# A change to a kernel

A Trainium2 kernel in Tile. Each change is traced through the code before it is run; then its result is given, and at the end why.

## The inputs

The reference program's inputs, by name, type and shape:

~~~text
x: float32 [128, 32, 512]
itok_B_78_3631: int32 [128]
L0_cond_log_dt: float32 [32]
L0_cond_C: float32 [32, 64, 2]
L0_cond_log_A_real: float32 [32, 64]
L0_cond_A_imag: float32 [32, 64]
L0_cond_D: float32 [32]
L0_ffn_gate_w: float32 [16, 512]
L0_ffn_bias: float32 [16]
L0_ffn_Wg: float32 [16, 256, 512]
L0_ffn_Wu: float32 [16, 256, 512]
L0_ffn_Wd: float32 [16, 512, 256]
L0_ffn_Sg: float32 [256, 512]
L0_ffn_Su: float32 [256, 512]
L0_ffn_Sd: float32 [512, 256]
~~~

## The kernel

This version passes the check below.

~~~python
import math
from contextlib import ExitStack
import numpy as np
import concourse.bass as bass
import concourse.tile as tile
from concourse import mybir
from concourse.masks import make_identity
from concourse._compat import with_exitstack
F32 = mybir.dt.float32
BF16 = mybir.dt.bfloat16
F16 = mybir.dt.float16
I32 = mybir.dt.int32
AF = mybir.ActivationFunctionType
ALU = mybir.AluOpType
AX = mybir.AxisListType
PSUM = bass.MemoryType.PSUM
SYNC = mybir.DependencyInfo(mybir.DependencyClass.Sync, mybir.DependencyReason.DATA)
P = 128
B, H, L, N = 128, 32, 512, 64
E, TOPK, I = 16, 4, 256
KT = L // P
IT = I // P
HB = 4
NB = H // HB
RB = 2
TB = HB * P
NC2 = H * N // P
PAD = P
YW = L + E
R = 8
SPARE = 16
ONE_HOTS = 32
AHEAD = 4
NT = (B * H * TOPK - E) // P + E
NT_MIN = B * H * TOPK // P
WSZ = 2 * KT * I + IT * L
TWO_PI = 2.0 * math.pi
C1 = 6.28125
C2 = math.floor((TWO_PI - C1) * 2.0**20) / 2.0**20
C3 = TWO_PI - C1 - C2
LN2_1 = 45426.0 / 65536.0
LN2_2 = math.log(2.0) - LN2_1
SERIES = [1.0 / math.factorial(n) for n in range(7, 0, -1)]
LA, LB = 32, 16
ROUND = 1.5 * 2.0**23
@with_exitstack
def ssm_moe_kernel(
    ctx: ExitStack,
    tc: tile.TileContext,
    x: bass.AP,
    x_t: bass.AP,
    length: bass.AP,
    log_dt: bass.AP,
    c_ri: bass.AP,
    log_a: bass.AP,
    a_imag: bass.AP,
    d_skip: bass.AP,
    gate_w: bass.AP,
    bias: bass.AP,
    w_all: bass.AP,
    out: bass.AP,
):
    nc = tc.nc
    WD = 2 * KT * I
    const = ctx.enter_context(tc.tile_pool(name="const", bufs=1))
    big = ctx.enter_context(tc.tile_pool(name="big", bufs=1))
    xp = ctx.enter_context(tc.tile_pool(name="xp", bufs=2))
    fp = ctx.enter_context(tc.tile_pool(name="fp", bufs=2))
    sp = ctx.enter_context(tc.tile_pool(name="sp", bufs=2))
    d1 = ctx.enter_context(tc.tile_pool(name="d1", bufs=1, space=bass.MemoryType.DRAM))
    ps_m = ctx.enter_context(tc.tile_pool(name="ps_m", bufs=2, space=PSUM))
    ps_g = ctx.enter_context(tc.tile_pool(name="ps_g", bufs=2, space=PSUM))
    ps_u = ctx.enter_context(tc.tile_pool(name="ps_u", bufs=2, space=PSUM))
    ps_o = ctx.enter_context(tc.tile_pool(name="ps_o", bufs=2, space=PSUM))
    conv = ctx.enter_context(ExitStack())
    ks1 = conv.enter_context(tc.tile_pool(name="ks1", bufs=1))
    yp = conv.enter_context(tc.tile_pool(name="yp", bufs=2))
    def small(name, shape, src, dtype=F32):
        t = const.tile(shape, dtype, tag=name, name=name)
        nc.sync.dma_start(out=t, in_=src)
        return t
    logs = const.tile([P, 2, NC2], F32, tag="logs", name="logs")
    for j in range(2):
        nc.sync.dma_start(
            out=logs[j * N : (j + 1) * N, 0, :], in_=log_dt[j].partition_broadcast(N)
        )
    nc.sync.dma_start(out=logs[:, 1, :], in_=log_a)
    aim = small("aim", [P, NC2], a_imag)
    cc = small("cc", [P, 2, NC2], c_ri)
    dsk = const.tile([LA, H, LB], F32, tag="dsk", name="dsk")
    nc.gpsimd.memset(dsk, 0.0)
    nc.sync.dma_start(out=dsk[LA - 1 : LA, :, LB - 1], in_=d_skip)
    len_row_i = small("len_row_i", [P, B], length.partition_broadcast(P), I32)
    len_col_i = small("len_col_i", [P, 1], length.unsqueeze(1), I32)
    bias_b = small("bias_b", [P, E], bias.partition_broadcast(P))
    gw = small("gw", [P, KT, E], gate_w)
    store = big.tile([P, 3 * WSZ + KT * H * P], F32, tag="store", name="store")
    yT = store[:, 2 * WSZ : 2 * WSZ + KT * H * P].rearrange(
        "p (n k t) -> p n k t", n=NB, k=KT
    )
    w_sh = store[:, 2 * WSZ + KT * H * P :]
    ring_flat = store[:, : R * WSZ]
    y_rows = d1.tile([B * H, YW], F32, tag="y_rows", name="y_rows")
    y_bh = y_rows.rearrange("(b h) w -> b h w", h=H)
    out_bh = out[: B * H, :].rearrange("(b h) l -> b h l", h=H)
    def load_xt(tb):
        t = xp.tile([P, KT, HB, P], F32, tag="x", name=f"xt{tb}")
        nc.sync.dma_start(out=t, in_=x_t[tb])
        return t
    def load_x(tb, name):
        t = xp.tile([P, HB, L], F32, tag="x", name=f"{name}{tb}")
        nc.sync.dma_start(out=t, in_=x[:, tb * HB : (tb + 1) * HB, :])
        return t
    ident = const.tile([P, P], F32, tag="ident", name="ident")
    make_identity(nc, ident)
    def iota(name, pattern, base, mult=0, shape=None):
        t = const.tile(shape or [P, pattern[0][1]], F32, tag=name, name=name)
        nc.gpsimd.iota(
            t,
            pattern,
            base=base,
            channel_multiplier=mult,
            allow_small_or_imprecise_dtypes=True,
        )
        return t
    lpos = iota("lpos", [[-1, L]], L - 1)
    cpos = iota("cpos", [[1, P]], 0)
    tpos = iota("tpos", [[1, NT]], 0)
    epos = iota("epos", [[1, E]], 0)
    ppos = iota("ppos", [[0, 1]], 0, 1)
    lab = const.tile([P, LA + LB], F32, tag="lab", name="lab")
    for part, n, step in ((lab[:, :LA], LA, LB), (lab[:, LA:], LB, 1)):
        nc.gpsimd.iota(
            part,
            [[-step, n]],
            base=step * (n - 1),
            channel_multiplier=0,
            allow_small_or_imprecise_dtypes=True,
        )
    half_pi = const.tile([P, 1], F32, tag="half_pi", name="half_pi")
    nc.gpsimd.memset(half_pi, math.pi / 2)
    ones = const.tile([P, P], BF16, tag="ones", name="ones")
    nc.gpsimd.memset(ones, 1.0)
    upto = const.tile([E, E], BF16, tag="upto", name="upto")
    nc.gpsimd.memset(upto, 1.0)
    nc.gpsimd.affine_select(
        out=upto,
        in_=upto,
        compare_op=ALU.is_ge,
        fill=0.0,
        base=0,
        pattern=[[1, E]],
        channel_multiplier=-1,
    )
    less = const.tile([E, P], BF16, tag="less", name="less")
    nc.gpsimd.memset(less, -float(KT - 1))
    run_on = const.tile([P, E, H], F32, tag="run_on", name="run_on")
    nc.gpsimd.memset(run_on, 1.0)
    nc.gpsimd.memset(run_on[:, :, 0:1], 0.0)
    run_e = const.tile([P, RB * HB, E], F32, tag="run_e", name="run_e")
    nc.gpsimd.memset(run_e, 1.0)
    nc.gpsimd.memset(run_e[:, :, 0:1], 0.0)
    len_col = const.tile([P, 1], F32, tag="len_col", name="len_col")
    nc.vector.tensor_copy(len_col, len_col_i)
    key_row = const.tile([P, B], F32, tag="key_row", name="key_row")
    nc.vector.tensor_copy(key_row, len_row_i)
    key_col = const.tile([P, 1], F32, tag="key_col", name="key_col")
    for key, raw, own in ((key_row, key_row, cpos), (key_col, len_col, ppos)):
        nc.vector.tensor_scalar(key, raw, 0.0, float(L), ALU.max, ALU.min)
        nc.vector.scalar_tensor_tensor(key, key, float(P), own, ALU.mult, ALU.subtract)
    longer = const.tile([P, B], BF16, tag="longer", name="longer")
    nc.vector.tensor_scalar(longer, key_row, key_col, None, ALU.is_lt)
    reach = const.tile([P, KT], BF16, tag="reach", name="reach")
    nc.vector.memset(reach, 1.0)
    for n in range(1, KT):
        nc.vector.tensor_scalar(
            reach[:, n : n + 1], len_col, float(n * P), None, ALU.is_gt
        )
    within = const.tile([P, L], F32, tag="within", name="within")
    nc.vector.tensor_scalar(within, lpos, len_col, None, ALU.is_lt)
    def ptile(name):
        return const.tile([P, NC2], F32, tag=name, name=name)
    def reduce_angle(r, k):
        nc.vector.tensor_scalar(k, r, 1.0 / TWO_PI, ROUND, ALU.mult, ALU.add)
        nc.vector.tensor_scalar(k, k, ROUND, None, ALU.subtract)
        for part in (C1, C2, C3):
            nc.vector.scalar_tensor_tensor(r, k, -part, r, ALU.mult, ALU.add)
        nc.vector.tensor_scalar(r, r, -math.pi, math.pi, ALU.max, ALU.min)
    def exp_parts(v, q, k, s):
        nc.vector.tensor_scalar(v, v, -87.0, 88.0, ALU.max, ALU.min)
        nc.vector.tensor_scalar(k, v, 1.0 / math.log(2.0), ROUND, ALU.mult, ALU.add)
        nc.vector.tensor_scalar(k, k, ROUND, None, ALU.subtract)
        for part in (LN2_1, LN2_2):
            nc.vector.scalar_tensor_tensor(v, k, -part, v, ALU.mult, ALU.add)
        nc.vector.tensor_scalar(q, v, SERIES[0], None, ALU.mult)
        for c in SERIES[1:]:
            nc.vector.scalar_tensor_tensor(q, q, c, v, ALU.add, ALU.mult)
        nc.vector.tensor_scalar(s, k, 127.0, 2.0**23, ALU.add, ALU.mult)
    def exp_into(dst, v, name):
        shape = list(v.shape)
        k, q = (ks1.tile(shape, F32, tag=f"exp_{t}", name=f"{name}_{t}") for t in "kq")
        s = ks1.tile(shape, I32, tag="exp_s", name=f"{name}_s")
        exp_parts(v, q, k, s)
        nc.vector.scalar_tensor_tensor(dst, q, 1.0, s.bitcast(F32), ALU.add, ALU.mult)
    NX = LA + LB
    CHUNKS = ((0, 2), (2, 4), (6, 4), (10, 6))
    NMAX = max(n for _, n in CHUNKS)
    WMAX = NMAX * NX
    def wide(name, w, dtype=F32, most=WMAX):
        return ks1.tile([P, most], dtype, tag=name, name=f"{name}{w}")[:, :w]
    dn = const.tile([P, 2, NC2], F32, tag="dn", name="dn")
    exp_into(dn.rearrange("p a c -> p (a c)"), logs.rearrange("p a c -> p (a c)"), "dn")
    dt, nar = dn[:, 0, :], dn[:, 1, :]
    dta_r, dta_i = ptile("dta_r"), ptile("dta_i")
    nc.vector.scalar_tensor_tensor(dta_r, nar, -1.0, dt, ALU.mult, ALU.mult)
    nc.vector.tensor_mul(dta_i, aim, dt)
    f_r = ks1.tile([P, NC2, 2, LB], F32, tag="f_r", name="f_r")
    f_i = ks1.tile([P, NC2, 2, LB], F32, tag="f_i", name="f_i")
    nc.gpsimd.memset(f_r, 0.0)
    nc.gpsimd.memset(f_i, 0.0)
    zero = const.tile([2 * NMAX, PAD], F32, tag="zero", name="zero")
    nc.gpsimd.memset(zero, 0.0)
    def waves(c0, n, lead):
        w = lead + n * NX
        v, r, k, q = (wide(t, w) for t in ("wv", "wr", "wk", "wq"))
        s, mag = wide("ws", w, I32), wide("wm", w)
        def pairs(t):
            return t[:, lead:].rearrange("p (c x) -> p c x", x=NX)
        by_l = lab.unsqueeze(1).to_broadcast([P, n, NX])
        nc.vector.tensor_mul(
            pairs(r), by_l, dta_i[:, c0 : c0 + n].unsqueeze(2).to_broadcast([P, n, NX])
        )
        nc.gpsimd.tensor_mul(
            pairs(v), by_l, dta_r[:, c0 : c0 + n].unsqueeze(2).to_broadcast([P, n, NX])
        )
        if lead:
            nc.vector.tensor_copy(r[:, :lead], dta_i)
            nc.vector.tensor_copy(v[:, :lead], dta_r)
        reduce_angle(r, k)
        nc.vector.scalar_tensor_tensor(k, r, -1.0, r, ALU.mult, ALU.max)
        nc.scalar.activation(k, k, AF.Sin, bias=half_pi, scale=-1.0)
        half = None
        if lead:
            half = ptile("half")
            nc.scalar.activation(half, r[:, :lead], AF.Sin, scale=0.5)
        nc.scalar.activation(r, r, AF.Sin)
        exp_parts(v, q, wide("we", w), s)
        s = s.bitcast(F32)
        nc.vector.scalar_tensor_tensor(mag, q, 1.0, s, ALU.add, ALU.mult)
        return tuple(pairs(t) for t in (mag, k, r)), (mag, q, s, r, half)
    first, (mag, q, s, r, half) = waves(*CHUNKS[0], NC2)
    t0, t1, t2, t3 = (ptile(f"t{i}") for i in range(4))
    ex, em1, er, ei = mag[:, :NC2], ptile("em1"), ptile("er"), ptile("ei")
    nc.vector.tensor_mul(t1, q[:, :NC2], s[:, :NC2])
    nc.vector.scalar_tensor_tensor(em1, s[:, :NC2], -1.0, t1, ALU.add, ALU.add)
    nc.vector.tensor_mul(t0, half, half)
    nc.vector.scalar_tensor_tensor(t0, t0, -2.0, ex, ALU.mult, ALU.mult)
    nc.vector.tensor_add(er, t0, em1)
    nc.vector.tensor_mul(ei, ex, r[:, :NC2])
    c_r, c_i = cc[:, 0, :], cc[:, 1, :]
    nr, ni = ptile("nr"), ptile("ni")
    nc.vector.tensor_mul(t0, c_r, er)
    nc.vector.tensor_mul(t1, c_i, ei)
    nc.vector.tensor_sub(nr, t0, t1)
    nc.vector.tensor_mul(t0, c_r, ei)
    nc.vector.tensor_mul(t1, c_i, er)
    nc.vector.tensor_add(ni, t0, t1)
    rd, m0, m1 = ptile("rd"), ptile("m0"), ptile("m1")
    nc.gpsimd.tensor_mul(m0, nar, nar)
    nc.gpsimd.tensor_mul(m1, aim, aim)
    nc.gpsimd.tensor_add(m0, m0, m1)
    nc.vector.reciprocal(rd, m0)
    nc.vector.tensor_mul(t0, ni, aim)
    nc.vector.tensor_mul(t1, nr, nar)
    nc.vector.tensor_sub(t0, t0, t1)
    nc.vector.tensor_mul(t2, ni, nar)
    nc.vector.tensor_mul(t3, nr, aim)
    nc.vector.tensor_add(t2, t2, t3)
    ct_r, ct_i = ptile("ct_r"), ptile("ct_i")
    nc.vector.scalar_tensor_tensor(ct_r, t0, 2.0, rd, ALU.mult, ALU.mult)
    nc.vector.scalar_tensor_tensor(ct_i, t2, 2.0, rd, ALU.mult, ALU.mult)
    kd_of, strip = {}, {}
    def kernels(c0, n, mag, cos, sin):
        cs = slice(c0, c0 + n)
        for j in range(2):
            rows = slice(j * N, (j + 1) * N)
            nc.vector.tensor_mul(f_r[rows, cs, j, :], cos[rows, :, LA:], mag[rows, :, LA:])
            nc.gpsimd.tensor_mul(f_i[rows, cs, j, :], sin[rows, :, LA:], mag[rows, :, LA:])
        shape = [P, n, LA]
        e_r, e_i, g_r, g_i, g_t = (
            wide(t, n * LA, most=NMAX * LA).rearrange("p (c a) -> p c a", a=LA)
            for t in ("ge_r", "ge_i", "gg_r", "gg_i", "gg_t")
        )
        nc.vector.tensor_mul(e_r, cos[:, :, :LA], mag[:, :, :LA])
        nc.gpsimd.tensor_mul(e_i, sin[:, :, :LA], mag[:, :, :LA])
        by_r = ct_r[:, cs].unsqueeze(2).to_broadcast(shape)
        by_i = ct_i[:, cs].unsqueeze(2).to_broadcast(shape)
        nc.vector.tensor_mul(g_r, e_r, by_r)
        nc.gpsimd.tensor_mul(g_t, e_i, by_i)
        nc.vector.tensor_add(g_r, g_r, g_t)
        nc.vector.tensor_mul(g_i, e_r, by_i)
        nc.gpsimd.tensor_mul(e_i, e_i, by_r)
        nc.vector.tensor_sub(g_i, g_i, e_i)
        pk = ps_o.tile([P, n, 2 * LB], F32, tag="o", name=f"pk{c0}")
        for c in range(n):
            for g, f in ((g_r, f_r), (g_i, f_i)):
                nc.tensor.matmul(
                    pk[:LA, c, :],
                    lhsT=g[:, c, :],
                    rhs=f[:, c0 + c, :, :].rearrange("p j b -> p (j b)"),
                    start=(f is f_r),
                    stop=(f is f_i),
                )
        krow = ks1.tile([LA, 2 * NMAX, LB], F32, tag="krow", name=f"krow{c0}")[:, : 2 * n, :]
        nc.vector.tensor_add(
            krow,
            pk[:LA, :, :].rearrange("a c (j b) -> a (c j) b", j=2),
            dsk[:, 2 * c0 : 2 * (c0 + n), :],
        )
        kd = d1.tile([2 * n, L + PAD], F32, tag=f"kd{c0}", name=f"kd{c0}")
        nc.sync.dma_start(out=kd[:, L:], in_=zero[: 2 * n, :])
        nc.sync.dma_start(out=kd[:, :L].rearrange("h (a b) -> a h b", a=LA), in_=krow)
        for h in range(2 * c0, 2 * (c0 + n)):
            kd_of[h] = kd[h - 2 * c0 : h - 2 * c0 + 1, :]
    def kernel_strip(tb):
        s = ks1.tile([P, HB, L], F32, tag="strip", name=f"strip{tb}", bufs=2)
        each = 1 if tb == 0 else HB
        for q in range(0, HB, each):
            kd = kd_of[tb * HB + q]
            nc.sync.dma_start(
                out=s[:, q : q + each, :],
                in_=bass.AP(kd.tensor, kd.offset, [[1, P], [PAD + L, each], [1, L]]),
            )
        strip[tb] = s
    def convolve(tb, q, xt, yb):
        h = tb * HB + q
        py = ps_g.tile([P, L], F32, tag="g", name=f"py{h}")
        for jt in range(KT):
            nc.tensor.matmul(
                py[:, : L - jt * P],
                lhsT=xt[:, jt, q, :],
                rhs=strip[tb][:, q, jt * P :],
                start=(jt == 0),
                stop=(jt == KT - 1),
            )
        nc.vector.tensor_mul(yb[:, q, :L], py, within)
        pt = ps_u.tile([P, KT, P], F32, tag="u", name=f"pt{h}")
        for kt in range(KT):
            nc.tensor.transpose(pt[:, kt, :], yb[:, q, kt * P : (kt + 1) * P], ident)
        nc.scalar.copy(yT[:, tb, :, q * P : (q + 1) * P], pt)
    sel = const.tile([P, E, H], F32, tag="sel", name="sel")
    choice = const.tile([P, H, E], F32, tag="choice", name="choice")
    pgs = {}
    def gates(tb):
        if tb % RB == 0:
            pgs[tb // RB] = ps_o.tile([P, 512], F32, tag="o", name=f"pg{tb}")
        pg = pgs[tb // RB]
        for q in range(HB):
            h = tb * HB + q
            n = h % (RB * HB)
            for lt in range(KT):
                nc.tensor.matmul(
                    pg[:, n * E : (n + 1) * E],
                    lhsT=yT[:, tb, lt, q * P : (q + 1) * P],
                    rhs=gw[:, lt, :],
                    start=(lt == 0),
                    stop=(lt == KT - 1),
                )
    def route(rb):
        nh = RB * HB
        hs = slice(rb * nh, (rb + 1) * nh)
        def stile(name, shape=(nh, E)):
            return sp.tile([P, *shape], F32, tag=name, name=f"{name}{rb}")
        def flat(t):
            return t.rearrange("p h e -> p (h e)")
        def over_e(t):
            return t.to_broadcast([P, nh, E])
        s, neg = stile("s"), stile("neg", (nh * E,))
        nc.vector.tensor_scalar(neg, pgs[rb][:, : nh * E], -1.0, None, ALU.mult)
        exp_into(neg, neg, f"sig{rb}")
        nc.vector.tensor_scalar(neg, neg, 1.0, None, ALU.add)
        nc.vector.reciprocal(flat(s), neg)
        nc.vector.tensor_add(s, s, bias_b.unsqueeze(1).to_broadcast([P, nh, E]))
        top = stile("top", (nh, 8))
        for n in range(nh):
            nc.vector.max(top[:, n, :], s[:, n, :])
        last = top[:, :, TOPK - 1 : TOPK]
        above, same, nth, free = stile("above"), stile("same"), stile("nth"), stile("free", (nh, 1))
        nc.vector.tensor_tensor(above, s, over_e(last), ALU.is_gt)
        nc.vector.tensor_tensor(same, s, over_e(last), ALU.is_equal)
        heads_run = run_e[:, :nh, :]
        nc.vector.tensor_tensor_scan(
            flat(nth), flat(heads_run), flat(same), 0.0, ALU.mult, ALU.add
        )
        nc.vector.tensor_reduce(free[:, :, 0], above, AX.X, ALU.add)
        nc.vector.tensor_scalar(free, free, -1.0, float(TOPK), ALU.mult, ALU.add)
        nc.vector.tensor_tensor(nth, nth, over_e(free), ALU.is_le)
        nc.vector.tensor_mul(same, same, nth)
        nc.vector.tensor_add(above, above, same)
        nc.vector.tensor_copy(sel[:, :, hs].rearrange("p e h -> p h e"), above)
        nc.vector.tensor_tensor_scan(
            flat(nth), flat(heads_run), flat(above), 0.0, ALU.mult, ALU.add
        )
        nc.vector.tensor_mul(choice[:, hs, :], nth, above)
        nc.vector.tensor_mul(s, s, above)
        tot = stile("tot", (nh, 1))
        nc.vector.tensor_reduce(tot[:, :, 0], s, AX.X, ALU.add)
        nc.vector.tensor_scalar(tot, tot, 1e-20, None, ALU.add)
        nc.vector.reciprocal(free, tot)
        cw = stile("cw")
        nc.vector.tensor_mul(cw, s, over_e(free))
        nc.sync.dma_start(out=y_bh[:, hs, L:], in_=cw)
    def shared(tb):
        xb = load_x(tb, "xr")
        z = fp.tile([P, IT, TB], F32, tag="z", name=f"z{tb}")
        for it in range(IT):
            pg = ps_g.tile([P, TB], F32, tag="g", name=f"g{tb}_{it}")
            pu = ps_u.tile([P, TB], F32, tag="u", name=f"u{tb}_{it}")
            for ps, w0 in ((pg, 0), (pu, I)):
                for kt in range(KT):
                    c0 = kt * 2 * I + w0 + it * P
                    nc.tensor.matmul(
                        ps,
                        lhsT=w_sh[:, c0 : c0 + P],
                        rhs=yT[:, tb, kt, :],
                        start=(kt == 0),
                        stop=(kt == KT - 1),
                    )
            sg = fp.tile([P, TB], F32, tag="sg", name=f"sg{tb}_{it}")
            nc.scalar.activation(sg, pg, AF.Silu)
            nc.vector.tensor_mul(z[:, it, :], sg, pu)
        for q in range(HB):
            po = ps_o.tile([P, L], F32, tag="o", name=f"o{tb}_{q}")
            for it in range(IT):
                c0 = WD + it * L
                nc.tensor.matmul(
                    po,
                    lhsT=z[:, it, q * P : (q + 1) * P],
                    rhs=w_sh[:, c0 : c0 + L],
                    start=(it == 0),
                    stop=(it == IT - 1),
                )
            nc.vector.tensor_add(xb[:, q, :], po, xb[:, q, :])
        return nc.sync.dma_start(out=out_bh[:, tb * HB : (tb + 1) * HB, :], in_=xb)
    def ctile(name, shape, dtype=F32):
        return cst.tile(shape, dtype, tag=name, name=name)
    def floor_div(out_, in_, by, n):
        nc.vector.tensor_scalar(
            out_, in_, 1.0 / by, -(by - 1) / (2.0 * by), ALU.mult, ALU.add
        )
        nc.vector.tensor_scalar(out_, out_, ROUND, None, ALU.add)
        nc.vector.tensor_scalar(out_, out_, ROUND, None, ALU.subtract)
    made = {}
    def slots():
        cnt = ctile("cnt", [P, E], BF16)
        cnt_f = ctile("cnt_f", [P, E])
        nc.vector.tensor_reduce(cnt_f, sel, AX.X, ALU.add)
        nc.vector.tensor_copy(cnt, cnt_f)
        yield
        pe = ps_m.tile([E, KT], F32, tag="m", name="pe")
        nc.tensor.matmul(pe, lhsT=cnt, rhs=reach, start=True, stop=True)
        many = ctile("many", [E, KT])
        nc.vector.tensor_copy(many, pe)
        nu, nu_b = ctile("nu", [E, 2]), ctile("nu_b", [E, 2], BF16)
        ntl, used = nu[:, 0:1], nu[:, 1:2]
        nc.vector.tensor_scalar(ntl, many[:, 0:1], float(P - 1), None, ALU.add)
        floor_div(ntl, ntl, P, 1)
        nc.vector.tensor_scalar(used, ntl, 0.0, None, ALU.is_gt)
        nc.vector.tensor_copy(nu_b, nu)
        pt = ps_m.tile([E, 2], F32, tag="m", name="pt_e")
        nc.tensor.matmul(pt, lhsT=upto, rhs=nu_b, start=True, stop=True)
        ends = ctile("ends", [E, 2])
        nc.vector.tensor_copy(ends, pt)
        tend, uend = ends[:, 0:1], ends[:, 1:2]
        tstart = ctile("tstart", [E, 1])
        nc.vector.tensor_sub(tstart, tend, ntl)
        first_slot = ctile("first_slot", [E, E], BF16)
        nc.vector.tensor_scalar(
            first_slot, ident[:E, :E], tstart, float(P), ALU.mult, ALU.mult
        )
        base = ps_m.tile([P, E], F32, tag="m", name="base")
        nc.tensor.matmul(base, lhsT=longer, rhs=cnt, start=True, stop=False)
        nc.tensor.matmul(base, lhsT=ones[:E, :], rhs=first_slot, start=False, stop=True)
        pos = ctile("pos", [P, E, H])
        nc.vector.tensor_tensor_scan(
            pos.rearrange("p e h -> p (e h)"),
            run_on.rearrange("p e h -> p (e h)"),
            sel.rearrange("p e h -> p (e h)"),
            0.0,
            ALU.mult,
            ALU.add,
        )
        nc.vector.tensor_sub(pos, pos, sel)
        nc.vector.tensor_add(pos, pos, base.unsqueeze(2).to_broadcast([P, E, H]))
        slot = ctile("slot", [P, TOPK, H])
        pick = ctile("pick", [P, H, E])
        for k in range(TOPK):
            nc.vector.scalar_tensor_tensor(
                pick, choice, float(k + 1), pos.rearrange("p e h -> p h e"), ALU.is_equal, ALU.mult
            )
            nc.vector.tensor_reduce(slot[:, k, :], pick, AX.X, ALU.add)
        stl, srow = ctile("stl", [P, TOPK, H]), ctile("srow", [P, TOPK, H])
        floor_div(stl, slot, P, TOPK * H)
        nc.vector.scalar_tensor_tensor(srow, stl, -float(P), slot, ALU.mult, ALU.add)
        t_e = tpos[:E, :]
        marks = ctile("marks", [E, KT + 1, NT], BF16)
        upto_n = ctile("upto_n", [E, KT - 1])
        nc.vector.tensor_scalar(
            upto_n, many[:, 1:], 1.0 / P, tstart, ALU.mult, ALU.add
        )
        nc.vector.tensor_scalar(marks[:, 0, :], t_e, tend, None, ALU.is_ge)
        nc.vector.tensor_scalar(marks[:, KT, :], t_e, tstart, None, ALU.is_lt)
        for n in range(1, KT):
            nc.vector.tensor_scalar(
                marks[:, n, :], t_e, upto_n[:, n - 1 : n], None, ALU.is_lt
            )
        used_b = ctile("used_b", [E, P], BF16)
        nc.vector.tensor_scalar(used_b, ones[:E, :], used, None, ALU.mult)
        pr = ps_m.tile([P, 3, NT], F32, tag="m", name="pr")
        nc.tensor.matmul(pr[:, 0, :], lhsT=ones[:E, :], rhs=marks[:, 0, :], start=True, stop=True)
        nc.tensor.matmul(pr[:, 1, :], lhsT=used_b, rhs=marks[:, 0, :], start=True, stop=True)
        for n in range(1, KT):
            nc.tensor.matmul(
                pr[:, 2, :], lhsT=ones[:E, :], rhs=marks[:, n, :], start=(n == 1), stop=False
            )
        nc.tensor.matmul(pr[:, 2, :], lhsT=less, rhs=marks[:, KT, :], start=False, stop=True)
        rows3 = ctile("rows3", [P, 3, NT])
        nc.scalar.copy(rows3, pr)
        num = rows3[:, 1, :]
        ntk = ctile("ntk", [P, NT], I32)
        nc.vector.tensor_scalar(ntk, rows3[:, 2, :], 1.0, None, ALU.add)
        texp = ctile("texp", [P, NT])
        nc.vector.tensor_scalar(texp, rows3[:, 0, :], float(E - 1), None, ALU.min)
        nc.vector.tensor_scalar(
            marks[:, 1, :], num[:E, :], float(R - 1), uend, ALU.add, ALU.is_ge
        )
        nc.vector.tensor_scalar(marks[:, 2, : R - 1], t_e[:, : R - 1], uend, None, ALU.is_ge)
        pl = ps_m.tile([P, 2, NT], F32, tag="m", name="pl")
        nc.tensor.matmul(pl[:, 0, :], lhsT=ones[:E, :], rhs=marks[:, 1, :], start=True, stop=True)
        nc.tensor.matmul(
            pl[:, 1, : R - 1], lhsT=ones[:E, :], rhs=marks[:, 2, : R - 1], start=True, stop=True
        )
        lexp, lexp0 = ctile("lexp", [1, NT], I32), ctile("lexp0", [1, R - 1], I32)
        nc.vector.tensor_scalar(lexp, pl[:1, 0, :], float(E - 1), None, ALU.min)
        nc.vector.tensor_scalar(lexp0, pl[:1, 1, : R - 1], float(E - 1), None, ALU.min)
        def trow(name, dtype=F32):
            return ctile(name, [1, NT], dtype)
        def mod_r(dst, src, add):
            nc.vector.tensor_scalar(
                dst, src, 1.0 / R, add / R - (R - 1) / (2.0 * R), ALU.mult, ALU.add
            )
            nc.vector.tensor_scalar(dst, dst, ROUND, None, ALU.add)
            nc.vector.tensor_scalar(dst, dst, ROUND, -float(R), ALU.subtract, ALU.mult)
            nc.vector.scalar_tensor_tensor(dst, src, float(add), dst, ALU.add, ALU.add)
        place, first = trow("place"), trow("first")
        woff, loff, load = trow("woff", I32), trow("loff", I32), trow("load", I32)
        mod_r(place, num[:1, :], 0)
        nc.vector.tensor_scalar(woff, place, float(WSZ), None, ALU.mult)
        mod_r(place, num[:1, :], R - 1)
        nc.vector.tensor_scalar(loff, place, float(WSZ), None, ALU.mult)
        nc.vector.memset(first, 1.0)
        nc.vector.tensor_tensor(first[:, 1:], num[:1, 1:], num[:1, : NT - 1], ALU.is_gt)
        nc.vector.scalar_tensor_tensor(
            load, pl[:1, 0, :], float(E), first, ALU.is_lt, ALU.mult
        )
        fresh = trow("fresh", I32)
        nc.vector.tensor_copy(fresh, first)
        full = trow("full", I32)
        nc.vector.tensor_scalar(full, rows3[:1, 0, :], float(E), None, ALU.is_lt)
        made.update(
            texp=texp, woff=woff, load=load, loff=loff, lexp=lexp, lexp0=lexp0, ntk=ntk, fresh=fresh, full=full
        )
        yield
        HALF = B * H // 2
        tok = ctile("tok", [P, H])
        nc.gpsimd.iota(
            tok,
            [[1, H]],
            base=-HALF,
            channel_multiplier=H,
            allow_small_or_imprecise_dtypes=True,
        )
        nc.vector.scalar_tensor_tensor(tok, tok, 0.0, tok, ALU.is_ge, ALU.add)
        cpos_h, tpos_h = ctile("cpos_h", [P, P], F16), ctile("tpos_h", [P, NT], F16)
        nc.vector.tensor_copy(cpos_h, cpos)
        nc.vector.tensor_copy(tpos_h, tpos)
        pa = ps_m.tile([P, NT], F32, tag="m", name="pa")
        n = 0
        for h in range(H):
            for k in range(TOPK):
                rows = sp.tile([P, P], F16, tag="rows", name=f"rows{h}_{k}", bufs=4)
                cols = sp.tile([P, NT], F16, tag="cols", name=f"cols{h}_{k}", bufs=4)
                nc.vector.tensor_scalar(
                    rows, cpos_h, srow[:, k, h : h + 1], None, ALU.is_equal
                )
                nc.vector.tensor_scalar(
                    cols,
                    tpos_h,
                    stl[:, k, h : h + 1],
                    tok[:, h : h + 1],
                    ALU.is_equal,
                    ALU.mult,
                )
                nc.tensor.matmul(
                    pa, lhsT=rows, rhs=cols, start=(n == 0), stop=(n == H * TOPK - 1)
                )
                n += 1
                if n % ONE_HOTS == 0 and n < H * TOPK:
                    yield
        empty, row, late = ctile("empty", [P, NT]), ctile("row", [P, NT]), ctile("late", [P, NT])
        get, put = ctile("get", [P, NT], I32), ctile("put", [P, NT], I32)
        nc.vector.tensor_scalar(empty, pa, 0.0, None, ALU.is_equal)
        nc.vector.tensor_scalar(late, pa, 0.0, None, ALU.is_gt)
        nc.vector.scalar_tensor_tensor(row, pa, float(HALF), late, ALU.add, ALU.subtract)
        nc.vector.tensor_copy(get, row)
        spare = ctile("spare", [P, SPARE, SPARE])
        nc.gpsimd.iota(
            spare,
            [[0, SPARE], [P, SPARE]],
            base=B * H - HALF,
            channel_multiplier=1,
            allow_small_or_imprecise_dtypes=True,
        )
        nc.vector.tensor_mul(empty, empty, spare.rearrange("p a b -> p (a b)")[:, :NT])
        nc.vector.tensor_add(put, empty, row)
        made.update(get=get, put=put)
        yield
    kernels(*CHUNKS[0], *first)
    kernel_strip(0)
    xb = load_xt(0)
    nc.sync.dma_start(out=w_sh, in_=w_all[E])
    later = list(CHUNKS[1:])
    for tb in range(NB):
        yb = yp.tile([P, HB, L], F32, tag="yb", name=f"yb{tb}")
        x_next = load_xt(tb + 1) if tb + 1 < NB else None
        for q in range(HB):
            convolve(tb, q, xb, yb)
        nc.sync.dma_start(out=y_bh[:, tb * HB : (tb + 1) * HB, :L], in_=yb)
        if later:
            c0, n = later.pop(0)
            kernels(c0, n, *waves(c0, n, 0)[0])
        if tb + 1 < NB:
            kernel_strip(tb + 1)
        gates(tb)
        if tb % RB == RB - 1:
            route(tb // RB)
        xb = x_next
    conv.close()
    cst = ctx.enter_context(tc.tile_pool(name="cst", bufs=1))
    gp = ctx.enter_context(tc.tile_pool(name="gp", bufs=2))
    def dep(of, on, why):
        tc.add_manual_dep(of.ins, on.ins.name, SYNC, reason=why)
    def load_expert(e, dst, cond=None):
        return nc.sync.dma_start(
            out=dst, in_=w_all[bass.ds(e, 1)].rearrange("o p w -> p (o w)"), cond=cond
        )
    def homes(pool, tag, shape, n):
        return [pool.tile(shape, F32, tag=tag, name=f"{tag}_{i}", bufs=n) for i in range(n)]
    def at(tiles, t):
        return tiles[t % len(tiles)]
    yg = homes(gp, "yg", [P, YW], AHEAD + 2)
    def gather(t):
        nc.gpsimd.indirect_dma_start(
            out=at(yg, t),
            out_offset=None,
            in_=y_rows[:, :],
            in_offset=bass.IndirectOffsetOnAxis(ap=made["get"][:, t : t + 1], axis=0),
        )
    def free_after(j):
        last = (max(j - 1, 0) * WSZ - 1) // (KT * TB)
        return min(last, NB - 1)
    adds, making = [], slots()
    loads = []
    gathered = 0
    next(making)
    for tb in range(NB):
        adds.append(shared(tb))
        next(making, None)
        while "get" in made and gathered < AHEAD:
            gather(gathered)
            gathered += 1
        while "lexp0" in made and len(loads) < R - 1 and free_after(len(loads)) <= tb:
            j = len(loads)
            e = nc.sync.value_load(made["lexp0"][0:1, j : j + 1], min_val=0, max_val=E - 1)
            loads.append(load_expert(e, ring_flat[:, j * WSZ : (j + 1) * WSZ]))
    put, texp, woff, load, loff, lexp, ntk, fresh, full = (
        made[t] for t in "put texp woff load loff lexp ntk fresh full".split()
    )
    w0s, k_ts = {}, {}
    yt = homes(gp, "yt", [P, KT, P], 2)
    wts = homes(gp, "wt", [P, 1], 4)
    junks = homes(gp, "junk", [P, E], 2)
    sgs = homes(gp, "sgt", [P, I], 2)
    zs = homes(gp, "zt", [P, I], 2)
    zts = homes(gp, "zT", [P, IT, P], 2)
    obs = homes(gp, "ob", [P, L], 3)
    p_t, p_gu = homes(ps_m, "m", [P, KT, P], 2), homes(ps_g, "g", [P, 2 * I], 2)
    p_z, p_o = homes(ps_u, "u", [P, IT, P], 2), homes(ps_o, "o", [P, L], 2)
    marks = {}
    def tokens(t):
        pt = at(p_t, t)
        for kt in range(KT):
            nc.tensor.transpose(pt[:, kt, :], at(yg, t)[:, kt * P : (kt + 1) * P], ident)
        nc.scalar.copy(at(yt, t), pt)
        nc.vector.scalar_tensor_tensor(
            at(junks, t),
            epos,
            texp[:, t : t + 1],
            at(yg, t)[:, L:],
            ALU.is_equal,
            ALU.mult,
            accum_out=at(wts, t),
        )
    def in_ring(t, mm):
        for other in loads[t + 1 :]:
            tc.declare_no_dep(mm.ins, other.ins, reason="another place of the ring")
        dep(mm, loads[t], "the tile's expert")
    def registers(t):
        w0s[t] = nc.tensor.value_load(
            woff[0:1, t : t + 1], min_val=0, max_val=(R - 1) * WSZ
        )
        k_ts[t] = nc.tensor.value_load(ntk[0:1, t : t + 1], min_val=1, max_val=KT)
    def inner(t):
        pgu = at(p_gu, t)
        k_t = k_ts[t]
        def products(n):
            for q in range(KT - n, KT):
                mm = nc.tensor.matmul(
                    pgu,
                    lhsT=at(yt, t)[:, q, :],
                    rhs=ring_flat[:, bass.ds(w0s[t] + q * 2 * I, 2 * I)],
                    start=(q == KT - n),
                    stop=(q == KT - 1),
                )
                in_ring(t, mm)
        with tc.If(k_t > 2) as many:
            with tc.If(k_t > 3) as all4:
                products(4)
            with all4.Else():
                products(3)
        with many.Else():
            with tc.If(k_t > 1) as two:
                products(2)
            with two.Else():
                products(1)
        sg = at(sgs, t)
        nc.scalar.activation(sg, pgu[:, :I], AF.Silu)
        nc.vector.scalar_tensor_tensor(
            at(zs, t), pgu[:, I:], at(wts, t), sg, ALU.mult, ALU.mult
        )
    def turn(t):
        for it in range(IT):
            nc.tensor.transpose(
                at(p_z, t)[:, it, :], at(zs, t)[:, it * P : (it + 1) * P], ident
            )
        nc.vector.tensor_copy(at(zts, t), at(p_z, t))
    def outer(t):
        po = at(p_o, t)
        for it in range(IT):
            mm = nc.tensor.matmul(
                po,
                lhsT=at(zts, t)[:, it, :],
                rhs=ring_flat[:, bass.ds(w0s[t] + WD + it * L, L)],
                start=(it == 0),
                stop=(it == IT - 1),
            )
            in_ring(t, mm)
        ob = at(obs, t)
        nc.vector.tensor_copy(ob, po)
        add = nc.gpsimd.indirect_dma_start(
            out=out,
            out_offset=bass.IndirectOffsetOnAxis(ap=put[:, t : t + 1], axis=0),
            in_=ob,
            in_offset=None,
            compute_op=ALU.add,
        )
        dep(add, marks[t], "the rows it adds to")
        for other in adds:
            tc.declare_no_dep(add.ins, other.ins, reason="other rows, or behind the mark")
        adds.append(add)
    def order(t):
        new = nc.sync.value_load(fresh[0:1, t : t + 1], min_val=0, max_val=1)
        with tc.If(new > 0):
            wait = nc.sync.nop()
            for other in adds:
                dep(wait, other, "the rows they add to")
        marks[t] = nc.sync.nop()
    with tc.manual_schedule(engines=None):
        def turn_of(step):
            if step + AHEAD < NT:
                gather(step + AHEAD)
            else:
                nc.gpsimd.nop()
            if step >= 2:
                order(step - 2)
                turn(step - 2)
            if step < NT:
                tokens(step)
            if 1 <= step <= NT:
                inner(step - 1)
            if step >= 2:
                outer(step - 2)
            if step < NT:
                registers(step)
            if 1 <= step < NT:
                t = step - 1
                e = nc.sync.value_load(lexp[0:1, t : t + 1], min_val=0, max_val=E - 1)
                to = nc.sync.value_load(loff[0:1, t : t + 1], min_val=0, max_val=(R - 1) * WSZ)
                go = nc.sync.value_load(load[0:1, t : t + 1], min_val=0, max_val=1)
                ld = load_expert(e, ring_flat[:, bass.ds(to, WSZ)], go)
                for other in loads:
                    tc.declare_no_dep(ld.ins, other.ins, reason="another place of the ring")
                loads.append(ld)
        for step in range(NT_MIN + 2):
            turn_of(step)
        def rest(step):
            if step == NT + 2:
                return
            _, (some,) = nc.values_load_multi_w_load_instructions(
                full[0:1, step - 2 : step - 1], min_val=0, max_val=1
            )
            with tc.If(some > 0):
                turn_of(step)
                rest(step + 1)
        rest(NT_MIN + 2)
def _laid_out(inputs):
    a = {k: np.asarray(v) for k, v in inputs.items()}
    wg, wu, wd = (
        np.concatenate([a[f"L0_ffn_W{k}"], a[f"L0_ffn_S{k}"][None]], axis=0) for k in "gud"
    )
    rows = E + 1
    wg, wu = (
        w[..., ::-1].reshape(rows, I, KT, P).transpose(0, 3, 2, 1) for w in (wg, wu)
    )
    wgu = np.concatenate([wg, wu], axis=3).reshape(rows, P, KT * 2 * I)
    wd = wd.reshape(rows, L, IT, P).transpose(0, 3, 2, 1).reshape(rows, P, IT * L)
    laid = {
        "x": a["x"],
        "x_t": a["x"].reshape(B, NB, HB, KT, P).transpose(1, 4, 3, 2, 0),
        "length": a["itok_B_78_3631"],
        "log_dt": a["L0_cond_log_dt"].reshape(NC2, 2).T,
        "c_ri": a["L0_cond_C"].reshape(NC2, P, 2).transpose(1, 2, 0),
        "log_a": a["L0_cond_log_A_real"].reshape(NC2, P).T,
        "a_imag": a["L0_cond_A_imag"].reshape(NC2, P).T,
        "d_skip": a["L0_cond_D"].reshape(1, H),
        "gate_w": a["L0_ffn_gate_w"][:, ::-1].reshape(E, KT, P).transpose(2, 1, 0),
        "bias": a["L0_ffn_bias"],
        "w_all": np.concatenate([wgu, wd], axis=2),
    }
    return {k: np.ascontiguousarray(v) for k, v in laid.items()}
def kernel(**inputs):
    import concourse.bacc as bacc
    from concourse.bass_utils import run_bass_kernel_spmd
    nc = bacc.Bacc("TRN2", target_bir_lowering=False, num_devices=1)
    arrays, args = {}, []
    for name, a in _laid_out(inputs).items():
        arrays[f"in_{name}"] = a
        args.append(
            nc.dram_tensor(
                f"in_{name}", a.shape, mybir.dt.from_np(a.dtype), kind="ExternalInput"
            ).ap()
        )
    args.append(nc.dram_tensor("out_0", (B * H + SPARE * P, L), F32, kind="ExternalOutput").ap())
    with tile.TileContext(nc) as tc:
        ssm_moe_kernel(tc, *args)
    r = run_bass_kernel_spmd(nc, [arrays], core_ids=[0])
    return np.asarray(r.results[0]["out_0"])[: B * H].reshape(B, H, L)
~~~

## The check

Each version is built for the chip and then run in the instruction-level simulator with its race detector on. The run must end, and the outputs must be finite and agree with the reference within bounds. A version can fail by a data race, a semaphore race, a deadlock, NaN or inf, wrong values, a read of memory that it has not written, or a refusal by the build. The simulator fills memory that was never written with NaN and refuses most reads of bytes that still belong to an earlier tile. Tile gives a tile its slot at its first write; tiles of one tag take their slots in the order in which the code first writes them, while other ready work may be reordered; a deadlock over slots is found when the kernel is built.

## Change 1, to the kernel above

~~~diff
--- before.py
+++ after.py
@@ -160,24 +160,6 @@
     run_e = const.tile([P, RB * HB, E], F32, tag="run_e", name="run_e")
     nc.gpsimd.memset(run_e, 1.0)
     nc.gpsimd.memset(run_e[:, :, 0:1], 0.0)
-    len_col = const.tile([P, 1], F32, tag="len_col", name="len_col")
-    nc.vector.tensor_copy(len_col, len_col_i)
-    key_row = const.tile([P, B], F32, tag="key_row", name="key_row")
-    nc.vector.tensor_copy(key_row, len_row_i)
-    key_col = const.tile([P, 1], F32, tag="key_col", name="key_col")
-    for key, raw, own in ((key_row, key_row, cpos), (key_col, len_col, ppos)):
-        nc.vector.tensor_scalar(key, raw, 0.0, float(L), ALU.max, ALU.min)
-        nc.vector.scalar_tensor_tensor(key, key, float(P), own, ALU.mult, ALU.subtract)
-    longer = const.tile([P, B], BF16, tag="longer", name="longer")
-    nc.vector.tensor_scalar(longer, key_row, key_col, None, ALU.is_lt)
-    reach = const.tile([P, KT], BF16, tag="reach", name="reach")
-    nc.vector.memset(reach, 1.0)
-    for n in range(1, KT):
-        nc.vector.tensor_scalar(
-            reach[:, n : n + 1], len_col, float(n * P), None, ALU.is_gt
-        )
-    within = const.tile([P, L], F32, tag="within", name="within")
-    nc.vector.tensor_scalar(within, lpos, len_col, None, ALU.is_lt)
     def ptile(name):
         return const.tile([P, NC2], F32, tag=name, name=name)
     def reduce_angle(r, k):
@@ -332,6 +314,26 @@
                 in_=bass.AP(kd.tensor, kd.offset, [[1, P], [PAD + L, each], [1, L]]),
             )
         strip[tb] = s
+    kernels(*CHUNKS[0], *first)
+    kernel_strip(0)
+    len_col = const.tile([P, 1], F32, tag="len_col", name="len_col")
+    nc.vector.tensor_copy(len_col, len_col_i)
+    key_row = const.tile([P, B], F32, tag="key_row", name="key_row")
+    nc.vector.tensor_copy(key_row, len_row_i)
+    key_col = const.tile([P, 1], F32, tag="key_col", name="key_col")
+    for key, raw, own in ((key_row, key_row, cpos), (key_col, len_col, ppos)):
+        nc.vector.tensor_scalar(key, raw, 0.0, float(L), ALU.max, ALU.min)
+        nc.vector.scalar_tensor_tensor(key, key, float(P), own, ALU.mult, ALU.subtract)
+    longer = const.tile([P, B], BF16, tag="longer", name="longer")
+    nc.vector.tensor_scalar(longer, key_row, key_col, None, ALU.is_lt)
+    reach = const.tile([P, KT], BF16, tag="reach", name="reach")
+    nc.vector.memset(reach, 1.0)
+    for n in range(1, KT):
+        nc.vector.tensor_scalar(
+            reach[:, n : n + 1], len_col, float(n * P), None, ALU.is_gt
+        )
+    within = const.tile([P, L], F32, tag="within", name="within")
+    nc.vector.tensor_scalar(within, lpos, len_col, None, ALU.is_lt)
     def convolve(tb, q, xt, yb):
         h = tb * HB + q
         py = ps_g.tile([P, L], F32, tag="g", name=f"py{h}")
@@ -625,22 +627,20 @@
         nc.vector.tensor_add(put, empty, row)
         made.update(get=get, put=put)
         yield
-    kernels(*CHUNKS[0], *first)
-    kernel_strip(0)
     xb = load_xt(0)
     nc.sync.dma_start(out=w_sh, in_=w_all[E])
-    later = list(CHUNKS[1:])
+    chunk_at = {0: CHUNKS[1], 2: CHUNKS[2], HB + 1: CHUNKS[3]}
     for tb in range(NB):
         yb = yp.tile([P, HB, L], F32, tag="yb", name=f"yb{tb}")
         x_next = load_xt(tb + 1) if tb + 1 < NB else None
         for q in range(HB):
             convolve(tb, q, xb, yb)
-        nc.sync.dma_start(out=y_bh[:, tb * HB : (tb + 1) * HB, :L], in_=yb)
-        if later:
-            c0, n = later.pop(0)
-            kernels(c0, n, *waves(c0, n, 0)[0])
-        if tb + 1 < NB:
-            kernel_strip(tb + 1)
+            if tb * HB + q in chunk_at:
+                c0, n = chunk_at[tb * HB + q]
+                kernels(c0, n, *waves(c0, n, 0)[0])
+            if q == 0 and tb + 1 < NB:
+                kernel_strip(tb + 1)
+        nc.scalar.dma_start(out=y_bh[:, tb * HB : (tb + 1) * HB, :L], in_=yb)
         gates(tb)
         if tb % RB == RB - 1:
             route(tb // RB)
@@ -697,10 +697,23 @@
     p_t, p_gu = homes(ps_m, "m", [P, KT, P], 2), homes(ps_g, "g", [P, 2 * I], 2)
     p_z, p_o = homes(ps_u, "u", [P, IT, P], 2), homes(ps_o, "o", [P, L], 2)
     marks = {}
+    def by_tiles(k_t, some):
+        with tc.If(k_t > 2) as many:
+            with tc.If(k_t > 3) as all4:
+                some(4)
+            with all4.Else():
+                some(3)
+        with many.Else():
+            with tc.If(k_t > 1) as two:
+                some(2)
+            with two.Else():
+                some(1)
     def tokens(t):
         pt = at(p_t, t)
-        for kt in range(KT):
-            nc.tensor.transpose(pt[:, kt, :], at(yg, t)[:, kt * P : (kt + 1) * P], ident)
+        def transposes(n):
+            for q in range(KT - n, KT):
+                nc.tensor.transpose(pt[:, q, :], at(yg, t)[:, q * P : (q + 1) * P], ident)
+        by_tiles(k_ts[t], transposes)
         nc.scalar.copy(at(yt, t), pt)
         nc.vector.scalar_tensor_tensor(
             at(junks, t),
@@ -722,7 +735,6 @@
         k_ts[t] = nc.tensor.value_load(ntk[0:1, t : t + 1], min_val=1, max_val=KT)
     def inner(t):
         pgu = at(p_gu, t)
-        k_t = k_ts[t]
         def products(n):
             for q in range(KT - n, KT):
                 mm = nc.tensor.matmul(
@@ -733,16 +745,7 @@
                     stop=(q == KT - 1),
                 )
                 in_ring(t, mm)
-        with tc.If(k_t > 2) as many:
-            with tc.If(k_t > 3) as all4:
-                products(4)
-            with all4.Else():
-                products(3)
-        with many.Else():
-            with tc.If(k_t > 1) as two:
-                products(2)
-            with two.Else():
-                products(1)
+        by_tiles(k_ts[t], products)
         sg = at(sgs, t)
         nc.scalar.activation(sg, pgu[:, :I], AF.Silu)
         nc.vector.scalar_tensor_tensor(
@@ -786,6 +789,7 @@
                 dep(wait, other, "the rows they add to")
         marks[t] = nc.sync.nop()
     with tc.manual_schedule(engines=None):
+        registers(0)
         def turn_of(step):
             if step + AHEAD < NT:
                 gather(step + AHEAD)
@@ -800,8 +804,8 @@
                 inner(step - 1)
             if step >= 2:
                 outer(step - 2)
-            if step < NT:
-                registers(step)
+            if step + 1 < NT:
+                registers(step + 1)
             if 1 <= step < NT:
                 t = step - 1
                 e = nc.sync.value_load(lexp[0:1, t : t + 1], min_val=0, max_val=E - 1)
~~~

### Trace

**Step 1. The hunks in order.**
- H1/H2: the block `len_col` … `within` moves behind `kernel_strip`'s definition. `kernels(*CHUNKS[0], *first)` and `kernel_strip(0)` now run just before it. Touches const tiles, `ps_o` tag "o", `krow`, `kd0`, tag "strip".
- H3: chunks 1 to 3 are traced inside the head loop at heads 0, 2 and `HB + 1` = 5. `kernel_strip(tb + 1)` moves to `q == 0`. The `y_bh` store moves to `nc.scalar`.
- H4: the If tree becomes `by_tiles`. `tokens` transposes only `q` in `KT - n .. KT - 1` into `p_t` (`ps_m`, tag "m"). The copy `nc.scalar.copy(at(yt, t), pt)` still covers the whole tile.
- H5: `inner` calls `by_tiles`.
- H6: `registers(0)` comes before the loop, and step `s` loads `registers(s + 1)`.

**Step 2. The moved length block.** Its inputs `len_col_i`, `len_row_i`, `cpos`, `ppos` and `lpos` are written at the top. `within` is first read in `convolve`, and `longer` and `reach` in `slots`, all traced later. `kernels` reads `ct_r`, `ct_i`, `f_r`, `dsk` and `zero`, none from this block. Each write precedes its first read.

**Step 3. Does `kd_of` hold each head when its strip is traced?** A chunk covers heads `2*c0 .. 2*(c0+n)-1`: 0–3, 4–11, 12–19, 20–31.
- Head 0: chunk 1 is traced, then `kernel_strip(1)` needs `kd_of[4]`. The `chunk_at` test stands above the strip test, so the key exists.
- Head 2: chunk 2. Head 4: strip 2 needs heads 8–11, rows 4–7 of the 8-row `kd2`.
- Head 5: chunk 3. Strips 3 and 4 (heads 12–19) are traced at heads 8 and 12. Strips 5 to 7 (heads 20–31) are traced at heads 16, 20 and 24.
- Each 4-head strip lies inside one `kd`, and the access pattern is unchanged. No key is missing.

**Step 4. Strip slots, `bufs=2`.** Strip `tb + 1` is written at head `4*tb` and takes the slot of strip `tb - 1`. The last reader of that strip is `convolve(tb - 1, 3)`, which depends on nothing later. Two strips are live at once and two slots exist.

**Step 5. `ps_o` tag "o", two slots.** The first-write order is `pk0`, `pk2`, `pk6`, `pg0`, `pk10`, `pg2`, and so on.
- `pk2` and `pk6` are released by their `krow` add.
- `pg0` stays live from `gates(0)` to `route(0)` after `tb = 1`.
- `pk10` at head 5 takes the other slot, freed by `pk6`. Its size is 6×64×4 = 1536 B, within one bank.
- `krow` has one slot and waits for the previous `kd` store, which waits on nothing later.
- The `wide` tags of chunk 2 wait for chunk 1's readers in `kernels`, which are traced earlier.

These waits form no cycle.

**Step 6. The store from `nc.scalar`.** The Trainium skill, "DMA: Bandwidth & Descriptors", states that a DMA issued from ACT is HWDGE like one from SP. This one is a plain F32 copy from SBUF to DRAM with no cast, so it is legal. `y_rows` is a pool tile, so `gather` stays ordered behind the store. Its ACT neighbours include the `yT` copies, and for its data the store waits only on DVE writes to `yb`.

**Step 7. Registers.** `tokens(0)` reads `k_ts[0]`, which `registers(0)` sets. `tokens(s)` reads what step `s - 1` loaded.
- NT = (16384 − 16)//128 + 16 = 143, and NT_MIN = 128.
- Step 129 loads `k_ts[130]`, which step 130 uses inside `rest`. Later loads sit in the enclosing If of their users.
- Step 141 loads index 142, the last column of `ntk`.
- The value is loaded by `nc.tensor`, and the new If bodies hold only TensorE transposes.
- `w0s[t]` now lives from step `t - 1` to `outer(t)` at step `t + 2`, one step longer than before. The register limit is not in the printed lines.

**Step 8. Arithmetic of the partial transposes.** `products(n)` reads `at(yt, t)[:, q, :]` for `q` in `KT - n .. 3`, exactly the blocks that `transposes(n)` writes under the same `k_ts[t]`. Blocks below `KT - n` of `yt` are never used by a matmul, so the values that are used stay the same.

**Step 9. Who wrote the blocks that the copy reads but the transposes skip?** `nc.scalar.copy(at(yt, t), pt)` reads all 4×128×4 = 2048 B per partition. `p_t` is two persistent tiles from `homes(ps_m, "m", [P, KT, P], 2)`: tile 0 serves even `t` and tile 1 serves odd `t`. Under these names only the transposes write. Earlier owners of those banks are `pe`, `pt_e`, `base`, `pr`, `pl` and `pa`. If `ntk[0]` or `ntk[1]` is below 4 on the first use, block 0 still belongs to an earlier tile and the read is refused. After one full write, skipped blocks hold finite data of tile `t - 2` under the same name. The question therefore reduces to `ntk[0]` and `ntk[1]`.

**Step 10. The values of `ntk[0]` and `ntk[1]`.**
- `many[e, n]` = Σ_b `cnt[b, e]`·`reach[b, n]`, the number of expert `e`'s tokens with length above `n*128`.
- `upto_n` = `many/128 + tstart`, and `marks[e, n, t]` = (`t < upto_n`).
- Experts with `tstart > t` add 1 for each of n = 1, 2, 3 and are cancelled by `less` = −3. Experts already finished add 0.
- So `ntk[t]` = 1 + the number of n with (t − tstart)·128 < `many[e, n]`.
- `longer[p, b]` = (`key_row[b] < key_col[p]`), so `base[b]` counts the tokens of longer rows, and slots run longest first.
- `ntk[0]` = 4 needs `many[e0, 3] > 0`.
- `ntk[1]` = 4 needs `many[e0, 3] > 128` when tile 1 belongs to the same first expert.

**Step 11. Are those conditions met?** The input values are not printed. An average expert holds 16384/16 = 1024 tokens.
- If lengths are spread evenly over 0..512, a quarter exceed 384. That gives about 256 tokens, which is above 128.
- The name `itok_B_78_3631` suggests lengths from 78 to 3631. The clamp `0.0, float(L), ALU.max, ALU.min` fits lengths above L. About nine rows in ten would then exceed 384, roughly 900 tokens.
- A skewed router could starve expert 0. With at most 128 tokens, tile 1 is the longest tile of the next expert and is full. The bad case is more than 128 tokens in all with at most 128 long ones, or no long token at all. At nine in ten long, that band is about 129–142 tokens, which is narrow.

On these figures both first uses write all four blocks.

**Step 12. Ordering across the new If.** The copy on ACT follows the transposes, and `tokens(t + 2)` overwrites the same bank after that copy. Both are accesses to one pool tile. `inner` has the same shape: matmuls in branches, then `nc.scalar.activation(sg, pgu[:, :I], AF.Silu)` outside, so the dependency is traced from the tile. The fp32 transposes overwrite and do not accumulate onto earlier blocks. `p_t` shares its bank with no other live tile.

**Step 13. Weighing.** No fault is certain. The riskiest new access is the whole-tile copy of `pt` after a partial transpose. It is closed by the longest-first order from `longer` and by the line `nc.vector.tensor_scalar(ntk, rows3[:, 2, :], 1.0, None, ALU.add)`, which gives 4 for tiles 0 and 1 on likely lengths. If that fails, the result is a refused read (G). A refusal over registers (H) is a lesser possibility. The forecast is a pass.

Verdict before the run: it passes the check (chance of passing: 77 in 100).

### Result

The version read memory that it had not written, or went out of bounds.

~~~text
RuntimeError: Attempt to read data for psum tensor m_1_2518 (id: 144) accessed memory that's potentially conflicting with
  - pa_1508 (line 589, id: 94)
~~~

## Trying a fix

Step 9 found this fault; step 11 dismissed it on guessed lengths. `m_1_2518` is `p_t[1]`, first used at `t` = 1; `pa_1508` still owns blocks its partial transposes skipped. Transposing all `KT` blocks on each home's first use supplies the missing writes without another engine's branch registers.

~~~diff
--- before.py
+++ after.py
@@ -714,5 +714,8 @@
             for q in range(KT - n, KT):
                 nc.tensor.transpose(pt[:, q, :], at(yg, t)[:, q * P : (q + 1) * P], ident)
-        by_tiles(k_ts[t], transposes)
+        if t < len(p_t):
+            transposes(KT)
+        else:
+            by_tiles(k_ts[t], transposes)
         nc.scalar.copy(at(yt, t), pt)
         nc.vector.scalar_tensor_tensor(
~~~

Tiles 0 and 1 each write four blocks of 512 B, so the whole 2048 B that the copy reads belongs to their homes. Later skipped blocks hold finite old values that `products` never uses. The gathered rows are already complete, and no tile or register is added. The remaining risk is a fault in the later branches, such as an ordering fault between partial transposes and the ACT copy, that the early refusal hid. Chance of passing: 88 in 100.

The patched version passed the check.

The run confirms that the refused read is gone and that it hid no second fault that the check finds; the patched version was not run on a chip. The patch cures the fault, because the first use of each `p_t` tile now writes everything the copy reads. It gives up the shortened transposes for `t` = 0 and 1 only. The other hunks passed together and were not tested alone.

## Why change 1 failed

The rule is the check's: most reads under a later tile's name of bytes that still belong to an earlier tile are refused, this ACT copy's among them. Before the change, the unconditional `for kt in range(KT)` wrote all of `pt` ahead of the copy.

Only the checker objects: by the code, `products(n)` reads just the blocks of `yt` written under the same `k_ts[t]` (chip not run). The patch therefore meets the check's rule; the values that `products` uses are the same without it.

The trace in hindsight. Steps 9 and 10 isolated the fault correctly: "The question therefore reduces to `ntk[0]` and `ntk[1]`." Step 11 went wrong. It admitted "The input values are not printed", then took a length range from the name `itok_B_78_3631`, assumed about 1024 tokens for the first expert, and concluded "both first uses write all four blocks". The result refutes that for tile 1. The step also claimed that, with at most 128 tokens in the first expert, tile 1 is the next expert's longest tile "and is full". No line gives that: `ntk[1]` is then 4 only if that expert has a token of length above 384, so the list of bad cases was incomplete.

Step 13 called the access "closed" by the longest-first order. That order only puts long tokens first; it does not give an expert more than 128 of them. The printed `value_load(ntk[0:1, t : t + 1], min_val=1, max_val=KT)` admits values 1 to 3 for every `t`, and no line forces 4 at `t` = 0 or 1. The suspicion was open and deserved far more weight than the forecast gave it.

The register concern of steps 7 and 13 was no fault: the patched version loads registers the same way.

Two details of the trace are wrong without bearing on the result. Step 5 gives `pk10` 6×64×4 = 1536 B; with `LB` = 16 its shape `[P, n, 2 * LB]` takes 6×32×4 = 768 B, still within one bank. Step 9 says that a skipped block holds data of tile `t - 2`; a block that tile `t - 2` skipped too holds older data, which is finite all the same.

To carry over. When writes to a persistent tile become conditional on a runtime value while a reader still covers the whole tile, check the first use of each slot under the smallest branch the code admits. A guess at input values does not close it; an unconditional first write, a narrowed read, or a proof that the first use takes the full branch does.
